# A change to a kernel

A Trainium2 kernel in Tile. Each change is traced through the code before it is run; then its result is given, and at the end why.

## The inputs

From the reference program:

~~~python
kernel_name = 'mk_cond_resid_d2_seqx_1024_8a9c8b'
def setup_inputs(seed: int = 0):
    np.random.seed(seed)
    _w = jnp.asarray
    def _rec_inputs():
        import jax
        import jax.numpy as jnp
        _rk = jax.random.key(seed)
        x = -0.000125 + 0.9999 * jax.random.normal(jax.random.fold_in(_rk, 1), (64, 256, 1024), jnp.float32)
        _lenS = 256 - jax.random.randint(jax.random.fold_in(_rk, 7), (64,), 0, max(1, 256 // 4) + 1, jnp.int32)
        _lenS2 = 256 - jax.random.randint(jax.random.fold_in(_rk, 8), (64,), 0, max(1, 256 // 4) + 1, jnp.int32)
        cond_1024 = (-0.00493535 + 1.00056 * jax.random.normal(jax.random.fold_in(_rk, 11), (64, 1024), jnp.float32))
        return x, cond_1024
    x, cond_1024 = _rec_inputs()
    def _L0_cond_setup():
        import jax, jax.numpy as jnp
        import numpy as np
        N, T, D, H = (64, 512, 1024, 1024)
        key = jax.random.key(seed)
        k1, k2, k3, k4 = jax.random.split(key, 4)
        x = jax.random.normal(k1, (N, T, D), dtype=jnp.float32)
        h0 = jax.random.normal(k2, (N, H), dtype=jnp.float32)
        Wx = jax.random.normal(k3, (D, H), dtype=jnp.float32) / np.sqrt(D)
        Wh = jax.random.normal(k4, (H, H), dtype=jnp.float32) / np.sqrt(H)
        b = jnp.zeros((H,), dtype=jnp.float32)
        return {'x': x, 'h0': h0, 'Wx': Wx, 'Wh': Wh, 'b': b}
    _L0_cond_all = _L0_cond_setup()
    _L0_cond_in = {k: v for k, v in _L0_cond_all.items() if k in ('Wx', 'Wh', 'b', )}
    del _L0_cond_all
    def _L1_cond_setup():
        import jax, jax.numpy as jnp
        import numpy as np
        INV_SQRT2 = 0.7071067811865476
        key = jax.random.key(seed)
        k1, k2, k3, k4 = jax.random.split(key, 4)
        B, N, d = (8, 4096, 1024)
        scale = 1.0 / np.sqrt(d)
        return {'v': jax.random.normal(k1, (B, N, d), dtype=jnp.float32), 'q_pool': jax.random.normal(k2, (B, d), dtype=jnp.float32), 'W1': jax.random.normal(k3, (d, d), dtype=jnp.float32) * scale, 'b1': jnp.zeros((d,), dtype=jnp.float32), 'W2': jax.random.normal(k4, (d, d), dtype=jnp.float32) * scale, 'b2': jnp.zeros((d,), dtype=jnp.float32)}
    _L1_cond_all = _L1_cond_setup()
    _L1_cond_in = {k: v for k, v in _L1_cond_all.items() if k in ('W1', 'b1', 'W2', 'b2', )}
    del _L1_cond_all
    return {
        "x": x,
        "cond_1024": cond_1024,
        "L0_cond_Wx": _L0_cond_in["Wx"],
        "L0_cond_Wh": _L0_cond_in["Wh"],
        "L0_cond_b": _L0_cond_in["b"],
        "L1_cond_W1": _L1_cond_in["W1"],
        "L1_cond_b1": _L1_cond_in["b1"],
        "L1_cond_W2": _L1_cond_in["W2"],
        "L1_cond_b2": _L1_cond_in["b2"],
    }
~~~

## The kernel

This version passes the check below.

~~~python
from contextlib import ExitStack
import numpy as np
import concourse.bacc as bacc
import concourse.bass as bass
import concourse.tile as tile
from concourse import mybir
from concourse._compat import with_exitstack
from concourse.bass_utils import run_bass_kernel_spmd
F32 = mybir.dt.float32
F32R = mybir.dt.float32r
I32 = mybir.dt.int32
BF16 = mybir.dt.bfloat16
AF = mybir.ActivationFunctionType
ALU = mybir.AluOpType
N, T, D = 64, 256, 1024
P = 128
R = 32
Q = P // R
B = D // P
G = N // R
F = D // Q
W = G * F
E = F // 2
KB = B // 2
S = 2
M = 2
NP = T // S
HALF = 512
HIGH = -(1 << 12)
UP = float(1 << 12)
DOWN = 1.0 / UP
WARM = 6
LATE = 3
AHEAD = 2
ALONE = LATE + B + 1
RINGS = 1024
BLOCK = 256
PLACE = 60
@with_exitstack
def tile_cond_resid(
    ctx: ExitStack,
    tc: tile.TileContext,
    xT: bass.AP,
    xN: bass.AP,
    condT: bass.AP,
    wx: bass.AP,
    wh: bass.AP,
    w1T: bass.AP,
    w2T: bass.AP,
    b: bass.AP,
    b1: bass.AP,
    b2: bass.AP,
    yT: bass.AP,
):
    nc = tc.nc
    const = ctx.enter_context(tc.tile_pool(name="const", bufs=1))
    wpool = ctx.enter_context(tc.tile_pool(name="weights", bufs=B))
    slabs = ctx.enter_context(tc.tile_pool(name="slabs", bufs=AHEAD + 4))
    split = ctx.enter_context(tc.tile_pool(name="split", bufs=1))
    xwpool = ctx.enter_context(tc.tile_pool(name="xw", bufs=3))
    work = ctx.enter_context(tc.tile_pool(name="work", bufs=2))
    sums = ctx.enter_context(tc.tile_pool(name="sums", bufs=1))
    dram = ctx.enter_context(tc.tile_pool(name="dram", bufs=2, space=bass.MemoryType.DRAM))
    one_pool = ctx.enter_context(tc.tile_pool(name="acc1", bufs=1, space=bass.MemoryType.PSUM))
    pairs = {}
    def slab(name: str):
        return slabs.tile([P, D], F32, tag="slab", name=name)
    def load_x(i: int):
        pairs[i] = slab(f"x{i}")
        return nc.sync.dma_start(out=pairs[i], in_=xT[i])
    def high_bits(v, name: str):
        t = split.tile([P, D], I32, tag="high", name=name)
        nc.vector.tensor_scalar(out=t, in0=v.bitcast(I32), scalar1=HIGH, scalar2=None, op0=ALU.bitwise_and)
        return t[:].bitcast(F32)
    def sums_tile(name: str):
        return wpool.tile([P, D], F32, tag="t", bufs=3 * KB // 2, name=name)
    def load_weight(k: int):
        raw = sums_tile(f"wx{k}") if k < 3 * KB // 2 else slab(f"wx{k}")
        (nc.sync if k else nc.scalar).dma_start(out=raw, in_=wx[k])
        return raw
    def split_weight(raw, k: int) -> list:
        w0 = high_bits(raw[:], f"wx_high{k}")
        three = [wpool.tile([P, D], F32R, tag=f"wx{i}", name=f"wx{i}_{k}") for i in range(3)]
        nc.scalar.copy(three[0], w0)
        nc.vector.tensor_sub(three[1], raw, w0)
        w1 = three[1][:].bitcast(F32)
        nc.vector.scalar_tensor_tensor(out=three[2], in0=w1, scalar=-UP, in1=w0, op0=ALU.mult, op1=ALU.add)
        nc.scalar.activation(three[1], w1, AF.Copy, scale=UP)
        return three
    def load_bias(v: bass.AP, pool, tag: str, name: str):
        t = pool.tile([P, G, F], F32, tag=tag, name=name)
        for q in range(Q):
            for g in range(G):
                nc.sync.dma_start(out=t[q * R : (q + 1) * R, g, :], in_=v[q : q + 1, :].broadcast_to((R, F)))
        return t[:].rearrange("p g f -> p (g f)")
    def halves(w):
        v = w[:].rearrange("p (q c e) -> p c q e", q=Q, c=2)
        return v[:, 0], v[:, 1]
    class StrassenWeight:
        def __init__(self, raw: list):
            b11, b12, b21, b22 = ([halves(v)[c] for v in raw[r * KB : (r + 1) * KB]] for r in range(2) for c in range(2))
            self.b12 = b12
            self.sides = {1: b11, 2: b21, 3: b22, 7: b12}
        def new(self, i: int, a: list, b: list) -> None:
            out = self.sides[i] = []
            for k in range(KB):
                if k % 2 == 0:
                    two = sums_tile(f"t{i}_{k}")[:].rearrange("p (k q e) -> p k q e", k=2, q=Q)
                out.append(two[:, k % 2])
                nc.vector.tensor_sub(out[k], a[k], b[k])
        def first(self) -> None:
            self.new(5, self.b12, self.sides[1])
        def second(self) -> None:
            self.new(6, self.sides[3], self.sides[5])
        def third(self) -> None:
            b = self.sides
            for k in range(KB):
                nc.vector.tensor_sub(self.b12[k], b[3][k], self.b12[k])
        def fourth(self) -> None:
            self.new(4, self.sides[2], self.sides[6])
    def strassen_product(out, a, i: int, first: bool = False) -> None:
        for k in range(KB):
            for q in range(Q):
                nc.tensor.matmul(
                    out=out[q * R : (q + 1) * R],
                    lhsT=a[:, k * R : (k + 1) * R],
                    rhs=wh_s.sides[i][k][:, q],
                    start=first and k == 0,
                    stop=k == KB - 1,
                    skip_group_check=True,
                    tile_position=(0, q * R),
                )
    def plain_product(ps, vT, w, k: int, of=None, start: bool = True, stop: bool = True) -> None:
        for g in range(G):
            col = of(g) if of else (g * B + k) * R
            for q in range(Q):
                nc.tensor.matmul(
                    out=ps[q * R : (q + 1) * R, g * F : (g + 1) * F],
                    lhsT=vT[:, col : col + R],
                    rhs=w[:, q * F : (q + 1) * F],
                    start=start and k == 0 and g == 0,
                    stop=stop and k == B - 1,
                    skip_group_check=True,
                    tile_position=(0, q * R),
                )
    def strassen_sides(hT, t: int):
        a11, a12, a21, a22 = (hT[:, i * E : (i + 1) * E] for i in range(4))
        s = sums.tile([P, 4, E], F32, tag="s", name=f"s{t}")
        nc.vector.tensor_add(s[:, 0], a21, a22)
        nc.vector.tensor_sub(s[:, 2], a11, a21)
        nc.vector.tensor_sub(s[:, 1], s[:, 0], a11)
        nc.vector.tensor_sub(s[:, 3], a12, s[:, 1])
        return {1: a11, 2: a12, 3: s[:, 3], 4: a22, 5: s[:, 0], 6: s[:, 1], 7: s[:, 2]}
    def flat(v):
        return v[:].rearrange("p i e -> p (i e)")
    def put(xw, t: int):
        acc = bank("acc", f"acc{t}")
        nc.scalar.copy(acc, flat(xw))
        return acc
    def h_product(acc, a: dict, t: int):
        m16, m57 = (bank(f"m{i}", f"m{i}_{t}") for i in (16, 57))
        m16, m5, m7 = m16[:, :E], m57[:, :E], m57[:, E : 2 * E]
        part = [acc[:, i * E : (i + 1) * E] for i in range(3)]
        y = sums.tile([P, 4, E], F32, tag="y", name=f"y{t}")
        u = sums.tile([P, E], F32, tag="u", name=f"u{t}")
        strassen_product(m16, a[1], 1, True)
        nc.scalar.copy(y[:, 0], m16)
        strassen_product(part[0], a[2], 2) if t != S else None
        strassen_product(m5, a[5], 5, True)
        strassen_product(m16, a[6], 6)
        nc.scalar.copy(u, m16)
        strassen_product(m7, a[7], 7)
        strassen_product(part[0], a[2], 2) if t == S else None
        if t == 1:
            for k in range(B - 2, B):
                gate_block(k)
        nc.vector.tensor_add(
            y[:, 1:3], m57[:, : 2 * E].rearrange("p (i e) -> p i e", i=2), u[:].unsqueeze(1).broadcast_to((P, 2, E))
        )
        nc.vector.tensor_add(y[:, 3], m7, y[:, 1])
        strassen_product(part[2], a[4], 4)
        strassen_product(part[1], a[3], 3)
        h = work.tile([P, W], F32, tag="h", bufs=1, name=f"h{t}")
        nc.vector.tensor_add(h, acc, flat(y))
        return h
    def bank(tag: str, name: str):
        return one_pool.tile([P, HALF], F32, tag=tag, name=name)
    def x_matmul(acc, v, which: int, h: int, k: int, start=False, stop=False) -> None:
        nc.tensor.matmul(
            out=acc[h],
            lhsT=v[:, k * P : (k + 1) * P],
            rhs=wx_s[k][which][:, h * HALF : (h + 1) * HALF],
            start=start and k == 0,
            stop=stop and k == B - 1,
        )
    class XWork:
        def __init__(self, i: int):
            self.i, x = i, pairs[i]
            self.high = high_bits(x[:], f"x_high{i}")
        def split(self) -> None:
            self.low()
            self.difference()
        def low(self) -> None:
            i, x = self.i, pairs[self.i]
            self.x1 = split.tile([P, D], F32R, tag="x1", name=f"x1_{i}")
            nc.vector.tensor_sub(self.x1, x, self.high)
        def difference(self) -> None:
            i = self.i
            self.x2 = split.tile([P, D], F32R, tag="x2", name=f"x2_{i}")
            nc.vector.scalar_tensor_tensor(
                out=self.x2, in0=self.high, scalar=1.0 + DOWN, in1=pairs[i], op0=ALU.mult, op1=ALU.subtract
            )
        def cast(self) -> None:
            self.x0 = split.tile([P, D], F32R, tag="x0", name=f"x0_{self.i}")
            nc.scalar.copy(self.x0, self.high)
        def begin(self) -> None:
            self.mixed = [bank(f"mixed{h}", f"mixed{h}_{self.i}") for h in range(2)]
            self.main = [bank(f"main{h}", f"main{h}_{self.i}") for h in range(2)]
        def take_mixed(self) -> None:
            self.sum = split.tile([P, D], F32, tag="sum", name=f"sum_{self.i}")
            for h in range(2):
                s = self.sum[:, h * HALF : (h + 1) * HALF]
                nc.scalar.activation(s, self.mixed[h], AF.Copy, scale=-1.0)
                nc.gpsimd.tensor_add(s, s, b_row[:, h * HALF : (h + 1) * HALF])
        def block(self, k: int) -> None:
            for h in range(2):
                x_matmul(self.main, self.x0, 0, h, k, start=True)
            for h in range(2):
                x_matmul(self.mixed, self.x2, 2, h, k, True, True)
            for h in range(2):
                x_matmul(self.main, self.x1, 1, h, k, stop=True)
        def whole(self, aligned: bool = False) -> None:
            self.begin()
            for h in range(2):
                for k in range(B):
                    x_matmul(self.mixed, self.x2, 2, h, k, True, True)
            for h in range(2):
                for k in range(B):
                    x_matmul(self.main, self.x1, 1, h, k, start=True)
            for h in range(2):
                for k in range(B):
                    if aligned and h == 1 and k == B - 2:
                        nc.tensor.addr_align(BLOCK, PLACE)
                    x_matmul(self.main, self.x0, 0, h, k, stop=True)
        def first(self) -> None:
            self.cast()
            self.begin()
            def low() -> None:
                for k in range(B):
                    x_matmul(self.main, self.x1, 1, 0, k, start=True)
            low() if self.i == 2 else None
            for h in range(2):
                for k in range(B):
                    x_matmul(self.mixed, self.x2, 2, h, k, True, True)
            self.take_mixed()
            low() if self.i > 2 else None
        def second(self) -> None:
            for k in range(B):
                x_matmul(self.main, self.x1, 1, 1, k, start=True)
            for h in range(2):
                for k in range(B):
                    x_matmul(self.main, self.x0, 0, h, k, stop=True)
        def finish(self) -> list:
            for h in range(2):
                self.finish_half(h)
            return self.relay()
        def finish_half(self, h: int) -> None:
            v = self.sum[:, h * HALF : (h + 1) * HALF]
            nc.vector.scalar_tensor_tensor(
                out=v, in0=self.main[h], scalar=1.0 + DOWN, in1=v, op0=ALU.mult, op1=ALU.add
            )
        def relay(self) -> list:
            return self.reload(self.store()[0])
        def store(self):
            d = dram.tile([P, D], F32, tag="sum_d", name=f"sum_d{self.i}")
            return d, nc.sync.dma_start(out=d, in_=self.sum)
        def reload(self, d, late: bool = False) -> list:
            d = d[:].rearrange("(s g m) (q f) -> s q m g f", s=S, g=G, q=Q)
            xw = []
            for s in range(S):
                name = f"xw{self.i * S + s}"
                if late and (self.i * S + s) % 4 == 3:
                    t = const.tile([P, 4, E], F32, tag="h0T", name=name)
                else:
                    t = xwpool.tile([P, 4, E], F32, tag="xw", name=name)
                for q in range(Q):
                    nc.sync.dma_start(
                        out=t[q * R : (q + 1) * R].rearrange("m (g c) e -> m g (c e)", g=G), in_=d[s, q]
                    )
                xw.append(t)
            return xw
    h0T = const.tile([P, W], F32, tag="h0T", name="h0T")
    b_row = const.tile([P, D], F32, tag="b_row", name="b_row")
    wx_raw = [load_weight(0)]
    pairs[0] = slab("x0")
    for part in (slice(0, 2 * P), slice(2 * P, D)):
        nc.sync.dma_start(out=pairs[0][:, part], in_=xT[0][:, part])
        if part.start == 0:
            wx_raw.append(load_weight(1))
    load_x(1)
    wx_raw += [load_weight(k) for k in range(2, B)]
    nc.sync.dma_start(out=h0T, in_=condT)
    wx_s, wh_raw = [], []
    for k in range(B):
        wh_raw.append(wpool.tile([P, D], F32, tag="wh", name=f"wh_{k}"))
        nc.sync.dma_start(out=wh_raw[k], in_=wh[k])
    b_n = load_bias(b.rearrange("o (q f) -> (o q) f", q=Q), xwpool, "xw", "b_n")
    nc.sync.dma_start(out=b_row, in_=b.broadcast_to((P, D)))
    load_x(2)
    ctx.enter_context(tc.manual_schedule(engines={mybir.EngineType.PE}))
    in_order = ExitStack()
    in_order.enter_context(tc.manual_schedule(engines={mybir.EngineType.DVE, mybir.EngineType.Activation}))
    idle = const.tile([P, W], BF16, tag="spare", name="idle")
    nc.vector.memset(idle, 0.0)
    for _ in range(WARM):
        nc.tensor.matmul(out=bank("m16", "unused"), lhsT=idle[:, :P], rhs=idle, start=True, stop=True)
    acc, acc1, gate_ps = bank("acc", "acc0"), bank("m57", "acc1_raw"), bank("gate", "gate_ps1")
    def x_block(k: int) -> None:
        for s, ps in enumerate((acc, acc1)):
            plain_product(ps, pairs[0], wx_raw[k], k, lambda g: (k * S + s) * N + g * R, stop=s == 1)
    def h_block(k: int) -> None:
        plain_product(acc, h0T, wh_raw[k], k, start=False)
    w1 = []
    def load_w1(k: int) -> None:
        w1.append(sums_tile(f"w1_{k}") if k < 3 * KB // 2 else slab(f"w1_{k}"))
        nc.sync.dma_start(out=w1[k], in_=w1T[k])
    def split_block(k: int) -> None:
        wx_s.append(split_weight(wx_raw[k], k))
    def gate_block(k: int) -> None:
        plain_product(gate_ps, h0T, w1[k], k)
    for k in range(B):
        x_block(k)
        split_block(k)
        if k == 0:
            now = XWork(1)
            now.split()
            now.cast()
            now.begin()
        if k in (3, 5):
            now.block(k // 4)
    for k in range(B):
        load_w1(k)
    for k in range(B):
        h_block(k)
    b1_n = load_bias(b1, const, "spare", "b1_n")
    def gate_hidden(z):
        tc.keep_in_program_order(nc.vector.tensor_add(z, gate_ps, z))
        s = work.tile([P, W], F32, tag="h", bufs=1, name="s1")
        nc.scalar.activation(s, z, AF.Sigmoid)
        nc.vector.tensor_mul(s, s, z)
        g1T = const.tile([P, W], F32, tag="factor", name="g1T")
        nc.vector.transpose(g1T, s)
        return g1T
    def gate_factor(z):
        nc.vector.tensor_add(z, gate_ps, z)
        nc.scalar.activation(z, z, AF.Sigmoid)
        factor = const.tile([P, W], F32, tag="factor", name="factor")
        nc.vector.transpose(factor, z)
        nc.vector.tensor_scalar_add(factor, factor, 2.0)
        return factor
    def blocks(v):
        return v[:].rearrange("p (g b m) -> p g b m", g=G, b=B)
    def x_step(t: int):
        x = pairs[t // S][:].rearrange("p (b s g m) -> p s g b m", b=B, s=S, g=G)
        return x[:, t % S]
    def of_step(x, s: int):
        return x[:].rearrange("p (b s g m) -> p s g b m", b=B, s=S, g=G)[:, s]
    def scale(x, s: int) -> None:
        nc.gpsimd.tensor_mul(of_step(x, s), of_step(x, s), blocks(factor))
    h = work.tile([P, W], F32, tag="h", bufs=1, name="h0")
    nc.vector.tensor_add(h, acc, b_n)
    kept, again, factor = [], [], None
    for t in range(ALONE):
        i, s = divmod(t, S)
        if s == 0 and t:
            xw = xw_next
        if t:
            h = h_product(acc, sides, t)
        hT = work.tile([P, W], F32, tag="hT", name=f"hT{t}")
        nc.scalar.activation(h, h, AF.Tanh)
        nc.vector.transpose(hT, h)
        sides = strassen_sides(hT, t)
        if t == 0:
            acc = bank("acc", "acc1")
            nc.vector.tensor_add(acc, acc1, b_n)
            for k in range(2, B):
                if k == B - 1:
                    for j in range(4):
                        gate_block(j)
                now.block(k)
            now.take_mixed()
            for k in range(4, B - 2):
                gate_block(k)
            later = XWork(2)
            wh_s = StrassenWeight(wh_raw)
            wh_s.first()
            wh_s.second()
            wh_s.third()
            wh_s.fourth()
            xw_next = now.finish()
            later.split()
        elif s == 0:
            acc = put(xw[1], t + 1)
            now.second()
            later = XWork(i + 2)
            later.split()
            xw_next = now.finish()
        if s == 1 and t + 1 < ALONE:
            now = later
            now.first()
            acc = put(xw_next[0], t + 1)
        if t == 1:
            in_order.close()
        if t == 2:
            g1T = gate_hidden(b1_n)
            b2_n = load_bias(b2, const, "h0T", "b2_n")
        x = pairs[i]
        if t == 0:
            hT0 = hT
        elif t == 1:
            for r, v in enumerate((hT0, hT)):
                tc.keep_in_program_order(nc.gpsimd.tensor_add(of_step(x, r), of_step(x, r), blocks(v)))
        elif t + 1 < ALONE:
            nc.gpsimd.tensor_add(of_step(x, s), of_step(x, s), blocks(hT))
        if LATE <= t < LATE + B:
            k = t - LATE
            if k == 0:
                gate_ps = bank("gate", "gate_ps2")
            w2 = slab(f"w2_{k}")
            nc.sync.dma_start(out=w2, in_=w2T[k])
            plain_product(gate_ps, g1T, w2, k)
            if k == B - 1:
                factor = gate_factor(b2_n)
        if t + 1 == ALONE:
            break
        if factor is not None:
            scale(x, s)
        elif s == S - 1:
            kept.append(dram.tile([P, D], F32, tag="kept", bufs=(LATE + B) // S, name=f"kept{i}"))
            nc.sync.dma_start(out=kept[i], in_=x)
        if s == S - 1:
            del pairs[i]
        if s == S - 1 or t + 2 == ALONE:
            load_x(i + 3)
    ctx.enter_context(
        tc.manual_schedule(
            engines={
                mybir.EngineType.DVE,
                mybir.EngineType.Activation,
                mybir.EngineType.Pool,
                mybir.EngineType.SP,
            }
        )
    )
    xws = {ALONE // S: xw_next}
    def quad(v, j: int):
        return v[:, j * E : (j + 1) * E]
    def put_part(t: int, j: int):
        part = bank(("acc", "m57", "gate")[j], f"acc{t}_{j}")[:, :E]
        nc.scalar.copy(part, xws[t // S][t % S][:, j])
        return part
    def residual(t: int, hT) -> None:
        v = x_step(t)
        nc.vector.tensor_add(v, v, blocks(hT))
    def not_ahead_of(dma, ins) -> None:
        tc.add_manual_dep(
            dma.ins,
            ins.ins.name,
            mybir.DependencyInfo(mybir.DependencyClass.Sync, mybir.DependencyReason.DATA),
            reason="transfers stay out of the products of h",
        )
    def store_y(i: int) -> None:
        nc.sync.dma_start(out=yT[i], in_=pairs.pop(i))
    groups = [M] * ((T - ALONE) // M - 2) + [(T - ALONE) % M + 2 * M]
    done = [ALONE // S - 1]
    loaded = [i + 3]
    def load_next() -> None:
        k = loaded[0] + 1
        if k > done[0] + 5:
            return
        if k < NP:
            load_x(k)
        elif k == NP:
            ends.append(slab("ends"))
            nc.sync.dma_start(out=ends[0][:, :W], in_=xN)
        loaded[0] = k
    def store_done(t: int) -> None:
        while (done[0] + 1) * S <= t + 1:
            store_y(done[0])
            done[0] += 1
    def beside_x(t: int, later, coming, scaled: list, end: int, mark):
        if later:
            d, dma = later.store()
            not_ahead_of(dma, mark)
        fresh = loaded[0] < NP
        load_next()
        if later:
            xws[later.i] = later.reload(d, True)
        now, half = coming, len(scaled) // 2
        many = now.i + 1 < NP and now.i <= end // S
        now.whole(not many)
        residual(t, hT)
        for r in scaled[: half + 1]:
            scale(pairs[r // S], r % S)
        if many:
            store_done(scaled[half])
            load_next()
        now.take_mixed()
        if mark:
            accs[:] = [put_part(t + 1, j) for j in range(3)]
        def prepare():
            if now.i + 1 == NP:
                return None
            nxt = XWork(now.i + 1)
            nxt.difference()
            nxt.low()
            return nxt
        nxt = prepare()
        if not fresh and not factors:
            x_n, factor_n = ends[0][:, :W], ends[0][:, W:]
            nc.vector.transpose(factor_n, factor)
            nc.vector.tensor_mul(x_n, x_n, factor_n)
            factors.append(factor_n)
        now.finish_half(0)
        now.finish_half(1)
        for r in scaled[half + 1 :]:
            scale(pairs[r // S], r % S)
        kept_step()
        if now.i <= end // S:
            d, _ = now.store()
            store_done(t)
            xws[now.i] = now.reload(d, True)
            if many:
                now = nxt
                now.cast()
                now.whole()
                now.take_mixed()
                nxt = prepare()
                now.finish_half(0)
                now.finish_half(1)
                return now, nxt
            return None, nxt
        store_done(t)
        return now, nxt
    again = []
    def kept_step() -> None:
        n, odd = divmod(gaps[0], 2)
        gaps[0] += 1
        def at(v, n: int):
            return v[n // S].rearrange("p (b s n) -> p s b n", b=B, s=S)[:, n % S]
        if n > S * len(kept):
            return
        if odd and again:
            v = again[0][:].rearrange("p (b g m) -> p g b m", b=B, g=G)
            nc.gpsimd.tensor_mul(v, v, blocks(factor))
        if not odd:
            if again:
                v = again.pop()[:].rearrange("p (b n) -> p b n", b=B)
                nc.sync.dma_start(out=at(yT, n - 1), in_=v)
            if n < S * len(kept):
                again.append(const.tile([P, W], F32, tag="spare", name=f"again{n}"))
                v = again[0][:].rearrange("p (b n) -> p b n", b=B)
                nc.sync.dma_start(out=v, in_=at(kept, n))
    accs = [put_part(ALONE, j) for j in range(3)]
    ends, factors, gaps = [], [], [0]
    later.cast()
    later, coming = beside_x(t, None, later, [t], t + groups[0], None)
    first = ALONE
    for t in range(ALONE, T):
        i, s = divmod(t, S)
        final = t == T - 1
        last_of_group = t == first + groups[0] - 1
        xw = xws[i][s]
        m16, m5, m7 = (bank(tag, f"{tag}_h{t}")[:, :E] for tag in ("m16", "main0", "main1"))
        y = sums.tile([P, 4, E], F32, tag="y", name=f"y{t}")
        u = sums.tile([P, E], F32, tag="u", name=f"u{t}")
        h = work.tile([P, W], F32, tag="h", bufs=1, name=f"h{t}")
        hT = None if final else work.tile([P, W], F32, tag="hT", name=f"hT{t}")
        nxt = [None] * 3
        def tanh(j: int) -> None:
            nc.scalar.activation(quad(h, j), quad(h, j), AF.Tanh)
        def transpose(j: int) -> None:
            if not final:
                nc.vector.transpose(quad(hT, j), quad(h, j))
        def put_next(j: int) -> None:
            if not last_of_group:
                nxt[j] = put_part(t + 1, j)
        def times_factor(v: slice) -> None:
            nc.vector.tensor_mul(h[:, v], h[:, v], ends[0][:, W + v.start : W + v.stop])
        def plus_x(v: slice) -> None:
            nc.vector.tensor_add(h[:, v], h[:, v], ends[0][:, v])
            nc.sync.dma_start(out=yT[i][:, W + v.start : W + v.stop], in_=h[:, v])
        strassen_product(m16, sides[1], 1, True)
        nc.scalar.copy(y[:, 0], m16)
        if t == first and coming is not None:
            coming.cast()
        strassen_product(accs[2], sides[4], 4)
        strassen_product(accs[0], sides[2], 2)
        strassen_product(m5, sides[5], 5, True)
        nc.vector.tensor_add(quad(h, 0), accs[0], y[:, 0])
        tanh(0)
        nc.vector.tensor_add(y[:, 3], m5, xw[:, 3])
        transpose(0)
        if final:
            times_factor(slice(0, E))
            plus_x(slice(0, E))
        elif t > T - 4:
            v = x_step(t - 1)
            nc.vector.tensor_mul(v, v, blocks(factor))
            store_y(i - 1) if t == T - S else None
        put_next(0)
        strassen_product(m16, sides[6], 6)
        mark = nc.scalar.copy(u, m16)
        nc.vector.tensor_add(y[:, 3], y[:, 3], u)
        nc.vector.tensor_add(y[:, 2], accs[2], u)
        put_next(2)
        strassen_product(m7, sides[7], 7, True)
        for o in (3, 2):
            nc.vector.tensor_add(quad(h, o), m7, y[:, o])
        tanh(3)
        tanh(2)
        nc.vector.tensor_add(y[:, 1], m5, u)
        transpose(3)
        strassen_product(accs[1], sides[3], 3)
        nc.vector.tensor_add(quad(h, 1), accs[1], y[:, 1])
        tanh(1)
        if final:
            times_factor(slice(F, W))
            times_factor(slice(E, F))
            plus_x(slice(E, F))
            plus_x(slice(F, W))
            break
        transpose(2)
        put_next(1)
        transpose(1)
        sides = strassen_sides(hT, t)
        accs = nxt
        if t == T - 2:
            last = slab("last")
            residual(t, hT)
            nc.vector.tensor_mul(blocks(last[:, :W]), x_step(t), blocks(factor))
            nc.sync.dma_start(out=yT[i][:, :W], in_=last[:, :W])
        elif last_of_group:
            group = range(first, t + 1)
            first = t + 1
            del groups[0]
            later, coming = beside_x(t, later, coming, list(group), t + groups[0], mark)
        else:
            residual(t, hT)
def kernel(x, cond_1024, L0_cond_Wx, L0_cond_Wh, L0_cond_b, L1_cond_W1, L1_cond_b1, L1_cond_W2, L1_cond_b2):
    def laid(a):
        return np.ascontiguousarray(np.asarray(a))
    def rows(w):
        return laid(np.asarray(w).reshape(Q, B, R, D).transpose(1, 0, 2, 3)).reshape(B, P, D)
    ins = {
        "xT": laid(np.asarray(x).reshape(N, NP, S, Q, B, R).transpose(1, 3, 5, 4, 2, 0)).reshape(NP, P, B * S * N),
        "xN": laid(np.asarray(x)[:, -1].reshape(G, R, Q, F).transpose(2, 1, 0, 3)).reshape(P, W),
        "condT": laid(np.asarray(cond_1024).reshape(G, R, Q, B, R).transpose(2, 4, 0, 3, 1)).reshape(P, W),
        "wx": rows(L0_cond_Wx),
        "wh": rows(L0_cond_Wh),
        "w1T": rows(np.asarray(L1_cond_W1).T),
        "w2T": rows(np.asarray(L1_cond_W2).T),
        "b": laid(L0_cond_b).reshape(1, D),
        "b1": laid(L1_cond_b1).reshape(Q, F),
        "b2": laid(L1_cond_b2).reshape(Q, F),
    }
    nc = bacc.Bacc("TRN2", target_bir_lowering=False, num_devices=1, dynamic_dma_scratch_size=RINGS)
    args = [nc.dram_tensor(name, a.shape, F32, kind="ExternalInput").ap() for name, a in ins.items()]
    args.append(nc.dram_tensor("yT", (NP, P, B * S * N), F32, kind="ExternalOutput").ap())
    with tile.TileContext(nc) as tc:
        tile_cond_resid(tc, *args)
    r = run_bass_kernel_spmd(nc, [ins], core_ids=[0])
    yT = r.results[0]["yT"]
    y = np.empty((G, R, NP, S, Q, B, R), np.float32)
    y[:, :, :-1] = yT[:-1].reshape(NP - 1, Q, R, B, S, G, R).transpose(5, 6, 0, 4, 1, 3, 2)
    y[:, :, -1] = yT[-1].reshape(Q, R, S, G, B, R).transpose(3, 5, 2, 0, 4, 1)
    y = y.reshape(N, T, D)
    y[:, -1] = yT[-1].reshape(Q, R, S, G, F)[:, :, 1].transpose(2, 1, 0, 3).reshape(N, D)
    return y
~~~

## The check

Each version is built for the chip and then run in the instruction-level simulator with its race detector on. The run must end, and the outputs must be finite and agree with the reference within bounds. A version can fail by a data race, a semaphore race, a deadlock, NaN or inf, wrong values, a read of memory that it has not written, or a refusal by the build. The simulator fills memory that was never written with NaN and refuses most reads of bytes that still belong to an earlier tile. Tile gives a tile its slot at its first write; tiles of one tag take their slots in the order in which the code first writes them, while other ready work may be reordered; a deadlock over slots is found when the kernel is built. The race detector takes semaphore waits and drains, with what follows from them, as order. Queue order serves between TensorE's matmuls and transposes, except in the row-tile case below; on another engine it does not order a compute instruction's write after an earlier compute instruction's read, whatever the distance. It also counts as data races, when nothing orders them, two engines on one PSUM bank and 32-partition quadrant, reads included; two matmuls from different row tiles of one tiling mode into one bank and quadrant; and two Pool instructions in which different Q7 cores both read or both write the same 16 partitions, the cores being counted from each operand's start partition. A wait on an engine's compute instruction covers its earlier compute instructions. Most reads of SBUF or PSUM bytes last written under another tensor's name are refused, padding included.

## Change 1, to the kernel above

~~~diff
--- before.py
+++ after.py
@@ -542,7 +542,14 @@
             return None, nxt
         store_done(t)
         return now, nxt
-    again = []
+    again, flows = [], [0]
+    def flow() -> None:
+        if gaps[0] <= S * len(kept) + 2 or t + M >= T:
+            return
+        n = flows[0]
+        flows[0] += 1
+        v = const.tile([P, W], F32, tag="spare", name=f"flow{n}")
+        nc.sync.dma_start(out=v, in_=wx[n % B][:, :W])
     def kept_step() -> None:
         n, odd = divmod(gaps[0], 2)
         gaps[0] += 1
@@ -594,6 +601,7 @@
         nc.scalar.copy(y[:, 0], m16)
         if t == first and coming is not None:
             coming.cast()
+        flow()
         strassen_product(accs[2], sides[4], 4)
         strassen_product(accs[0], sides[2], 2)
         strassen_product(m5, sides[5], 5, True)
@@ -609,12 +617,14 @@
             nc.vector.tensor_mul(v, v, blocks(factor))
             store_y(i - 1) if t == T - S else None
         put_next(0)
+        flow()
         strassen_product(m16, sides[6], 6)
         mark = nc.scalar.copy(u, m16)
         nc.vector.tensor_add(y[:, 3], y[:, 3], u)
         nc.vector.tensor_add(y[:, 2], accs[2], u)
         put_next(2)
         strassen_product(m7, sides[7], 7, True)
+        flow()
         for o in (3, 2):
             nc.vector.tensor_add(quad(h, o), m7, y[:, o])
         tanh(3)
~~~

### Trace

1. The diff, hunk by hunk.
 - Hunk 1 adds the counter `flows` and the function `flow()`. It makes a `const` tile of tag `"spare"`, shape `[P, W]` F32, and fills it by `nc.sync.dma_start` from `wx[n % B][:, :W]`. It is guarded by `gaps[0] <= S * len(kept) + 2 or t + M >= T`.
 - Hunk 2 calls `flow()` before the product with `accs[2]`.
 - Hunk 3 calls it after `put_next(0)` and again after the `m7` product. No PSUM bank is touched.

2. Operands. W = G*F = 2*256 = 512, and `wx[n % B]` is [128, 1024] with n % 8 in 0..7, so the slice is [128, 512] F32 into [128, 512] F32. It is a plain copy without a cast, on SP, which the Trainium skill's DMA page allows on the hardware path. `wx` is an input that nothing writes. The tag's size does not grow, since `again{n}` already has this shape and dtype. The flow tile is never read, so no unwritten byte is reached through it.

3. The slot. `const` is opened with `bufs=1`, so `"spare"` has a single slot. Its owners in order are `idle`, `b1_n`, then `again0`, `again1` and so on from `kept_step`, with the flow tiles now in between. Is every `again` tile finished with when a flow tile asks for the slot?

4. Value of the guard. `kept` grows where `factor is None` and s == 1. `factor` is set at t = LATE + B - 1 = 10. Appends therefore occur at t = 1, 3, 5, 7, 9, giving len(kept) = 5, which agrees with `bufs=(LATE + B) // S` = 5. The guard passes once `gaps[0]` exceeds 2*5 + 2 = 12, that is from 13 on.

5. Unit of `gaps`. `n, odd = divmod(gaps[0], 2)` followed by `gaps[0] += 1` spends two calls on each kept step.
 - Call g = 0: n = 0, even, `again0` is made and loaded.
 - Call g = 1: odd, Pool multiplies it.
 - Call g = 2: n = 1, `again.pop()` is stored to `yT`, and `again1` is loaded.
 - Call g = 12: n = 6, `again5` is stored. Since 6 < 10, `again6` is made and loaded.
 - Call g = 20: n = 10, `again9` is stored and no new tile is made.

 The tag is thus busy until g = 20 has run, when `gaps[0]` is 21. The guard opens at 13, as though the count were of kept steps rather than half-steps.

6. Is 13 reached in this run? `ALONE` = 12, and `groups` holds 244//2 - 2 = 120 twos and a final 4. The first `beside_x`, before the loop, runs g = 0. Groups end at t = 13, 15, ..., running g = 1, 2, ..., so g = 12 runs at t = 35. In `beside_x`, `kept_step()` stands before every return, so no call is skipped. At t = 36 `gaps[0]` is 13 and t + M = 38 < 256, so the first `flow()` call makes `flow0` and issues its DMA.

7. State at that DMA. `again6` was loaded at t = 35. Its Pool multiply comes in the call g = 13 at t = 37, and its store, `nc.sync.dma_start(out=at(yT, n - 1), in_=v)`, in the call g = 14 at t = 39. Tile releases a tile after all its accessors, so the slot is free only when that store has completed. `flow0`'s first write needs that same slot.

8. Can the scheduler put the store of `again6` ahead of `flow0`'s DMA? Both are on `nc.sync`. The `manual_schedule` entered after the first loop names `EngineType.SP` along with DVE, Activation and Pool, so the SP queue keeps the written order. `flow0`'s DMA comes before the store at t = 39. The DMA waits for the release, the release waits for the store, and the store stands behind the DMA on SP. Nothing breaks this cycle. It does not depend on timing.

9. Could the write go through instead and spoil `again6`? Tile gives the slot at first write only from what is free, so the overwrite is never emitted, and wrong values or a stale read do not come first.

10. Remaining places. The second and third calls at t = 36 would ask for the same slot behind the first, adding only more waiters. Past `gaps[0]` = 21, successive flow tiles would be simple write-after-write on SP with Tile's waits. The end guard gives a return from t = 254 on.

11. Weighing. The sole fault found is the slot cycle on `"spare"` at t = 36, certain on every schedule that keeps SP in order, and met while the kernel is built, before any value exists. The forecast is a deadlock found by the build.

Verdict before the run: it deadlocks (chance of passing: 3 in 100).

### Result

The version deadlocked.

~~~text
DeadlockException: Deadlock detected!
Tile flow0_7336 (needed by I-7337, InstDMACopy from kernel.py::552) is waiting for a slot of tag 'spare' of pool 'const' (bufs=1); all of that tag's slots are held by again6_7307.
Tile sum_20_7685 (needed by I-7686, InstActivation from kernel.py::223) is waiting for a slot of tag 'sum' of pool 'split' (bufs=1); all of that tag's slots are held by sum_19_7287.
If the tiles on a line above must be live at the same time, raise bufs= for their tag or give some of them another tag.
  line 680, in kernel: with tile.TileContext(nc) as tc:
~~~

## Trying a fix

Steps 5 to 8 found it: `flow0` waits for the one `'spare'` slot, held by `again6`, whose store follows on SP; `sum_20` waiting on `sum_19` is likely a consequence. The guard must count two calls per kept step, staying shut through `gaps[0]` = 20.

~~~diff
--- before.py
+++ after.py
@@ -545,5 +545,5 @@
     again, flows = [], [0]
     def flow() -> None:
-        if gaps[0] <= S * len(kept) + 2 or t + M >= T:
+        if gaps[0] <= 2 * S * len(kept) or t + M >= T:
             return
         n = flows[0]
~~~

Call g = 20 ends t = 51 and stores `again9` on SP without making another tile. The guard then opens at `gaps[0]` = 21, so `flow0` at t = 52 waits only on earlier work. Later flow tiles wait on their predecessor alone. The change still issues about 606 copies; a second fault hidden behind them, in SP order or semaphores, is possible but none is visible, and no space is added. Chance of passing: 94 in 100.

The patched version passed the check.

The run confirms that no build deadlock or checker fault remains with the guard opening at 21; the patched version was not run on a chip. The patch cures the fault for the check and adds no wait. It gives up the 48 copies that the original guard would have admitted from t = 36 to t = 51, three per step. The message's `sum` line belongs to the same stop: the store of `sum_19` is written on SP at t = 37, behind `flow0`'s copy, and `sum_20` needs the slot that this store frees. No other place needs mending.

## Why change 1 failed

A tile of a `bufs=1` tag gets the slot at its first write, once its earlier owner is released, so that owner's last access must not stand behind this write in a queue kept in program order. The check states the slot rule; `manual_schedule` fixes SP's order. Before the change, `kept_step` alone used `"spare"` in this loop, and it wrote each `again` tile's store ahead of the next tile's load.

On a chip. The build stops while the instructions are being ordered, so no program exists and nothing reaches a chip.

The trace in hindsight. Step 8 decided it, and steps 4 to 6 supplied numbers that the recount bears out. The result also settles step 9's doubt: the slot was not handed over, and the build stopped. Step 10's later flow tiles, written once the `again` chain is over, are accepted in the patched version. The trace did not foresee the message's `sum` line.

To carry over. When a new tile joins a single-buffer tag, find the counter value at which the previous owner's last access is written, in the counter's own unit, and compare it with the value at which the new guard opens. The guard must open only after it where that last access would otherwise stand behind the new tile's first write in a queue held in program order, or wait for something that does.
